# A change to a kernel

A Trainium2 kernel in raw Bass. Each change is traced through the code before it is run; then its result is given, and at the end why.

## The inputs

From the reference program:

~~~python
kernel_name = 'mk_adj_resnorm_d4_adj_r2_2fde83'
~~~

The reference program's inputs, by name, type and shape:

~~~text
x: float32 [16, 512, 128]
adj: float32 [512, 512]
L0_gnn_weight: float32 [128, 128]
L0_gnn_bias: float32 [128]
L1_gnn_w3_w: float32 [128, 256]
L1_gnn_w3_b: float32 [128]
L1_gnn_u3_w: float32 [128, 128]
L1_gnn_u3_b: float32 [128]
L1_gnn_w4_w: float32 [128, 256]
L1_gnn_w4_b: float32 [128]
L1_gnn_w5_w: float32 [128, 256]
L1_gnn_w5_b: float32 [128]
L1_gnn_u5_w: float32 [128, 128]
L1_gnn_u5_b: float32 [128]
L2_gnn_W: float32 [128, 128]
L2_gnn_b: float32 [128]
L3_gnn_W: float32 [2, 128, 128]
L3_gnn_e: float32 [1, 128]
L3_gnn_bias: float32 [128]
~~~

## The kernel

This version passes the check below.

~~~python
from contextlib import ExitStack
import concourse.bass as bass
from concourse import mybir
P = 128
B, N, D = 16, 512, 128
T = N // P
STEPS = 5
EPS_NORM, EPS_LN = 1e-12, 1e-5
NEG = -9000000000000000.0
LOWEST = -3.0e38
COUNT_CAP = 200.0
F32 = mybir.dt.float32
F32R = mybir.dt.float32r
BF16 = mybir.dt.bfloat16
I32 = mybir.dt.int32
ALU = mybir.AluOpType
ACT = mybir.ActivationFunctionType
AX = mybir.AxisListType
L0, L2, L3 = 0, STEPS + 1, STEPS + 2
UNITS = B * (STEPS + 3)
LAST = B * STEPS
AFTER = B * (STEPS + 1)
LOOP_FROM = 2 * B
LOOPS = STEPS - 2
STATE_LAG = 4
LAGS = {"turn": (0, 0), "add": (1, 1), "stats": (6, 1), "shift": (7, 2), "norm": (11, 3), "split": (12, 4), "back": (13, 5)}
RING = 16
SLOTS = UNITS + 2 + LAGS["norm"][1] + 1
def stage(u):
    return u // B
def is_step(u):
    return B <= u < AFTER
def is_inner(u):
    return B <= u < LAST
def turn_lag(u):
    return STATE_LAG if is_step(u) else 2
NORMED = sorted((u for u in range(UNITS) if not is_inner(u)), key=lambda u: (u + turn_lag(u), -u))
SPLIT = [u for u in NORMED if stage(u) != L3]
def norms_at(s, what):
    return [u for u in NORMED if u + turn_lag(u) + LAGS[what][stage(u) != L0] == s]
def shared(n):
    return stage(n) == L0 or n == UNITS - 1 or len(norms_at(n + turn_lag(n) + LAGS["norm"][1], "norm")) == 2
SHARED = [u for u in NORMED if shared(u)]
ADJ_AT = 1
BEFORE_AT = 2
OWNER_AT = 3
CHOSEN_AT = 5
VALUE_AT = 9
WEIGHTS_AT = 13
D_ROW_AT = B + 3
SUM_AT = 3
LATE_AT = 4
EXP_AT = VALUE_AT + 1
EYE_AT = B
L2_ROWS_AT = D_ROW_AT + 1
MIX_MADE_AT = B + 4
W_SELF_AT = 2 * B - 1
L2_AT = L2_ROWS_AT + 6
MIX_AT = AFTER + 5
DIAGONAL_AT = AFTER + 4
def turns_at(s):
    found = []
    if is_inner(s - STATE_LAG):
        found.append(("state", s - STATE_LAG))
    if ADJ_AT <= s < ADJ_AT + T:
        found.append(("adj", s - ADJ_AT))
    if MIX_AT <= s < MIX_AT + T:
        found.append(("mix", s - MIX_AT))
    found += [("back", u) for u in norms_at(s, "split") if stage(u) in (L0, L2)]
    if s == BEFORE_AT:
        found.append(("before", 0))
    if s == OWNER_AT:
        found.append(("owner", 0))
    if WEIGHTS_AT <= s < WEIGHTS_AT + 2:
        found.append(("weights", s - WEIGHTS_AT))
    if CHOSEN_AT <= s < CHOSEN_AT + T:
        found.append(("chosen", s - CHOSEN_AT))
    if VALUE_AT <= s < VALUE_AT + T:
        found.append(("value", s - VALUE_AT))
    if s == D_ROW_AT:
        found.append(("d_row", 0))
    if s == DIAGONAL_AT:
        found.append(("diagonal", 0))
    found += [("result", u) for u in norms_at(s, "turn") if is_step(u)]
    return found
TURNS = [x for s in range(SLOTS) for x in turns_at(s)]
TURN_NO = {x: i for i, x in enumerate(TURNS)}
def read_by_act(turn):
    return turn[0] == "back" and stage(turn[1]) == L0
def reads(k):
    return sum(read_by_act(x) == read_by_act(TURNS[k]) for x in TURNS[:k + 1])
def nth(order, u):
    return order.index(u) + 1
def y_count(u):
    return u + 1 if u < B else u - B * STEPS + 1
def flat(v):
    return v.rearrange("p a n -> p (a n)")
def graph_layers(nc, x, adj, w0, b0, w3, b3, u3, ub3, w4, b4, w5, b5, u5, ub5, w2, b2, wl3, e, bl3, mix_dram, out):
    with ExitStack() as ctx:
        def sb(name, shape, dt=F32):
            return ctx.enter_context(nc.sbuf_tensor(name, shape, dt))
        def sem(name):
            return ctx.enter_context(nc.semaphore(name))
        def bank(name):
            return ctx.enter_context(nc.psum_tensor(name, [P, N], F32))
        res = sb("res", [P, B, T, D])
        nat_hi = sb("nat_hi", [P, B, T, D], F32R)
        nat_lo = sb("nat_lo", [P, B, T, D], F32R)
        feat = sb("feat", [P, B, N])
        adj_hi = sb("adj_hi", [P, T, N], F32R)
        adj_lo = sb("adj_lo", [P, T, N], F32R)
        eye_hi = sb("eye_hi", [P, T, N], F32R)
        eye_lo = sb("eye_lo", [P, T, N], F32R)
        later = sb("later", [P, T, N])
        with nc.sbuf_tensor("rows", [P, T, N], F32) as rows:
            pass
        with ExitStack() as again:
            def part(name, dt):
                return again.enter_context(nc.sbuf_tensor(name, [P, N], dt))
            feat_hi, feat_lo, reset_hi, reset_lo = (part(n, F32R) for n in ("feat_hi", "feat_lo", "reset_hi", "reset_lo"))
        diag_m, diag_row = (sb(n, [P, N]) for n in ("diag_m", "diag_row"))
        self_hi, self_lo = (sb(n, [P, N], F32R) for n in ("self_hi", "self_lo"))
        agg_hi = sb("agg_hi", [P, 2, N], F32R)
        agg_lo = sb("agg_lo", [P, 2, N], F32R)
        gate_r = sb("gate_r", [P, 2, N])
        gate_z = sb("gate_z", [P, 2, N])
        cand = sb("cand", [P, 2, N])
        W_R, W_ZR, W_H, W_L2, U_GATE, U_CAND, W_L0, W_L3 = range(8)
        W_SELF = W_L0
        w_hi = sb("w_hi", [P, 8, D], F32R)
        w_lo = sb("w_lo", [P, 8, D], F32R)
        w_self = sb("w_self", [P, D])
        ident = sb("ident", [P, P])
        ones = sb("ones", [P, P])
        B_L0, B_R, B_Z, B_H, B_L2, B_L3 = range(6)
        bias = sb("bias", [P, 6])
        neg = sb("neg", [P, 1])
        cap = sb("cap", [P, 1])
        half = sb("half", [P, T])
        length = sb("length", [P, 4, T])
        stats = sb("stats", [P, 4, T, 6])
        mean_var = sb("mean_var", [P, RING, T, 2])
        rstd = sb("rstd", [P, RING, T])
        shift = sb("shift", [P, RING, T])
        e_last = sb("e_last", [P, 1])
        e_col = sb("e_col", [P, 1])
        row_sum, row_d, row_max, exp_sum, exp_inv, diag = (sb(n, [P, T]) for n in
                                                          ("row_sum", "row_d", "row_max", "exp_sum", "exp_inv", "diag"))
        before, upto, kcol = (sb(n, [P, 1]) for n in ("before", "upto", "kcol"))
        kcol_int = sb("kcol_int", [P, 1], I32)
        def as_bf16(a, b):
            return flat(feat[:, a:b, :]).bitcast(BF16)
        count = as_bf16(4, 6)
        mask = as_bf16(6, 8)
        late = mask
        chosen = feat[:, 8:12, :]
        mix = feat[:, 12:16, :]
        diag_d = feat[:, 10, :]
        d_row = feat[:, 11, :]
        kk_int = feat[:, 0, 0:P].bitcast(I32)
        kk = feat[:, 0, P:2 * P]
        owner = feat[:, 1, 0:P]
        tri = feat[:, 2, P:P + P // 2].bitcast(BF16)
        raw = flat(gate_z[:, :, :])
        RAW_W3, RAW_W4, RAW_W5, RAW_U3, RAW_U5 = 0, 2 * D, 4 * D, 6 * D, 7 * D
        raw0, raw_l3, raw2 = (cand[:, 0, i * D:(i + 1) * D] for i in range(3))
        bias_raw = cand[:, 0, 3 * D:3 * D + 5]
        folded = cand[:, 1, 0:3 * D].rearrange("p (a d) -> p a d", a=3)
        square_out = cand[:, 1, 3 * D:4 * D]
        owner_t = raw0
        owner_b = raw_l3[:, 0:P // 2].bitcast(BF16)
        agg_ps = [bank(f"agg_ps{i}") for i in range(2)]
        gate_ps = [bank(f"gate_ps{i}") for i in range(2)]
        cand_ps = [bank(f"cand_ps{i}") for i in range(2)]
        turn_ps = [bank(f"turn_ps{i}") for i in range(2)]
        prep_ps = agg_ps + gate_ps
        first_in, param_in, stored = sem("first_in"), sem("param_in"), sem("stored")
        adj_in = [sem(f"adj_in{t}") for t in range(T)]
        x_in = [sem(f"x_in{b}") for b in range(B)]
        const_made, consts = sem("const_made"), 6
        chain_dve, chain_pool = sem("chain_dve"), sem("chain_pool")
        ident_made, eye_turned = sem("ident_made"), sem("eye_turned")
        eye_hi_made, eye_lo_made, eye_made = sem("eye_hi_made"), sem("eye_lo_made"), sem("eye_made")
        w0_hi_made, w0_lo_made = sem("w0_hi_made"), sem("w0_lo_made")
        folded_made, w_hi_made = sem("folded_made"), sem("w_hi_made")
        adj_hi_made = sem("adj_hi_made")
        row_sum_made, row_d_made, diag_d_made, l2_made = sem("row_sum_made"), sem("row_d_made"), sem("diag_d_made"), sem("l2_made")
        mask_made, neg_made, counted, owner_made = sem("mask_made"), sem("neg_made"), sem("counted"), sem("owner_made")
        owner_t_made, late_added = sem("owner_t_made"), sem("late_added")
        max_made, exp_made, mix_made = sem("max_made"), sem("exp_made"), sem("mix_made")
        count_made, diag_apart, diag_in, diag_m_made = sem("count_made"), sem("diag_apart"), sem("diag_in"), sem("diag_m_made")
        mix_stored, mix_loaded = sem("mix_stored"), sem("mix_loaded")
        x_hi_made, x_lo_first, x_lo_rest = sem("x_hi_made"), sem("x_lo_first"), sem("x_lo_rest")
        agg_done, agg_hi_made, agg_lo_made = sem("agg_done"), sem("agg_hi_made"), sem("agg_lo_made")
        gate_done = sem("gate_done")
        z_done, cand_done = sem("z_done"), sem("cand_done")
        feat_hi_made, feat_lo_made = sem("feat_hi_made"), sem("feat_lo_made")
        r_made, y_made = sem("r_made"), sem("y_made")
        reset_made, reset_hi_made, reset_lo_made = sem("reset_made"), sem("reset_hi_made"), sem("reset_lo_made")
        z_made, cand_made = sem("z_made"), sem("cand_made")
        diff_made, move_made, state_made = sem("diff_made"), sem("move_made"), sem("state_made")
        turned, by_rows = sem("turned"), sem("by_rows")
        turn_read, turn_read_act, rows_read = sem("turn_read"), sem("turn_read_act"), sem("rows_read")
        state_hi_made = sem("state_hi_made")
        squared, length_made, shift_made = sem("squared"), sem("length_made"), sem("shift_made")
        added, statted, aggregated = sem("added"), sem("statted"), sem("aggregated")
        stats_made, rstd_made = sem("stats_made"), sem("rstd_made")
        normed, normed_act = sem("normed"), sem("normed_act")
        split_hi_made, split_lo_made = sem("split_hi_made"), sem("split_lo_made")
        self_hi_made, self_lo_made = sem("self_hi_made"), sem("self_lo_made")
        w_self_hi_made, w_self_lo_made = sem("w_self_hi_made"), sem("w_self_lo_made")
        l2_hi_made, l2_lo_made, mix_hi_made = sem("l2_hi_made"), sem("l2_lo_made"), sem("mix_hi_made")
        def wait_normed(eng, u):
            if shared(u):
                eng.wait_ge(normed, nth(SHARED, u))
            eng.wait_ge(normed_act, nth(NORMED, u))
        def run(eng, slot):
            for s in range(LOOP_FROM):
                slot(s, lambda v: v)
            with eng.Fori(0, LOOPS * B, B) as done:
                for s in range(LOOP_FROM, LOOP_FROM + B):
                    slot(s, lambda v: v + done)
            for s in range(LOOP_FROM + LOOPS * B, SLOTS):
                slot(s, lambda v: v)
        block = ctx.enter_context(nc.Block())
        @block.sync
        def _(sp):
            def col(v):
                return v.rearrange("(d o) -> d o", o=1)
            def load_x(b):
                sp.dma_start(res[:, b, :, :], x[b].rearrange("(p t) d -> p t d", t=T)).then_inc(x_in[b], 16)
            for t in range(T):
                sp.dma_start(rows[:, t, :], adj.rearrange("(p t) m -> t p m", t=T)[t]).then_inc(adj_in[t], 16)
            load_x(0)
            sp.dma_start(raw0, w0).then_inc(first_in, 16)
            sp.dma_start(raw_l3, wl3[1]).then_inc(first_in, 16)
            sp.dma_start(bias[:, B_L0:B_L0 + 1], col(b0)).then_inc(first_in, 16)
            for b in range(1, 4):
                load_x(b)
            for src, at in ((w3, RAW_W3), (w4, RAW_W4), (w5, RAW_W5)):
                sp.dma_start(raw[:, at:at + 2 * D], src).then_inc(param_in, 16)
            sp.dma_start(raw[:, RAW_U3:RAW_U3 + D], u3).then_inc(param_in, 16)
            sp.dma_start(raw[:, RAW_U5:RAW_U5 + D], u5).then_inc(param_in, 16)
            load_x(4)
            sp.dma_start(raw2, w2).then_inc(param_in, 16)
            sp.dma_start(w_self[:, :], wl3[0]).then_inc(param_in, 16)
            sp.dma_start(bias[:, B_L2:B_L2 + 1], col(b2)).then_inc(param_in, 16)
            sp.dma_start(bias[:, B_L3:B_L3 + 1], col(bl3)).then_inc(param_in, 16)
            for i, v in enumerate((b3, b4, b5, ub3, ub5)):
                sp.dma_start(bias_raw[:, i:i + 1], col(v)).then_inc(param_in, 16)
            sp.dma_start(e_col[:, :], e.rearrange("o k -> k o")).then_inc(param_in, 16)
            sp.dma_start(e_last[:, :], e[0:1, P - 1:P].to_broadcast([P, 1])).then_inc(param_in, 16)
            for b in range(5, B):
                load_x(b)
            sp.wait_ge(mix_made, T)
            sp.dma_start(mix_dram.rearrange("(p t) m -> p t m", t=T), mix).then_inc(mix_stored, 16)
            sp.wait_ge(mix_stored, 16)
            sp.wait_ge(l2_lo_made, T)
            sp.dma_start(later[:, :, :], mix_dram.rearrange("(p t) m -> p t m", t=T)).then_inc(mix_loaded, 16)
            sp.dma_start(diag[:, :], mix_dram.rearrange("n m -> (n m)")[0:N * N:N + 1]
                         .rearrange("(p t) -> p t", t=T), allow_slow_non_contiguous=True).then_inc(diag_in, 16)
            for u in range(UNITS - B, UNITS):
                wait_normed(sp, u)
                sp.dma_start(out[u % B].rearrange("(p t) d -> p t d", t=T), res[:, u % B, :, :]).then_inc(stored, 16)
            sp.wait_ge(stored, 16 * B)
        PARAMS = 16 * 16
        @block.scalar
        def _(act):
            act.wait_ge(x_in[0], 16)
            act.activation(nat_hi[:, 0, :, :], res[:, 0, :, :], ACT.Copy).then_inc(x_hi_made, 1)
            for k in range(T):
                act.wait_ge(eye_turned, k + 1)
                act.activation(eye_hi[:, k, :], prep_ps[k][:, :], ACT.Copy).then_inc(eye_hi_made, 1)
            act.wait_ge(first_in, 48)
            act.activation(w_hi[:, W_L0:W_L3 + 1, :], cand[:, 0, 0:2 * D].rearrange("p (a d) -> p a d", d=D),
                           ACT.Copy).then_inc(w0_hi_made, 1)
            for b in range(1, 3):
                act.wait_ge(x_in[b], 16)
                act.activation(nat_hi[:, b, :, :], res[:, b, :, :], ACT.Copy).then_inc(x_hi_made, 1)
            def norm(n, first, end):
                i = NORMED.index(n)
                act.wait_ge(rstd_made, i + 1)
                act.wait_ge(shift_made, i + 1)
                for t in range(first, end):
                    last = act.activation(res[:, n % B, t, :], res[:, n % B, t, :], ACT.Identity,
                                          scale=rstd[:, i % RING, t:t + 1], bias=shift[:, i % RING, t:t + 1])
                if end == T:
                    last.then_inc(normed_act, 1)
            def slot(s, ahead):
                u = s - 2
                if is_step(u):
                    act.wait_ge(z_done, ahead(u - B + 1))
                    if u >= B + 2:
                        act.wait_ge(move_made, ahead(u - B - 1))
                    act.activation(gate_z[:, u % 2, :], gate_ps[u % 2][:, :], ACT.Sigmoid,
                                   bias=bias[:, B_Z:B_Z + 1]).then_inc(z_made, 1)
                for n in norms_at(s, "split"):
                    if stage(n) != L3:
                        wait_normed(act, n)
                        act.activation(nat_hi[:, n % B, :, :], res[:, n % B, :, :], ACT.Copy).then_inc(split_hi_made, 1)
                for n in norms_at(s, "back"):
                    if stage(n) == L0:
                        k = TURN_NO["back", n]
                        act.wait_ge(turned, k + 1)
                        if n in (4, 6, 8, 10, 12):
                            act.wait_ge(turned, TURN_NO["chosen", T - 1] + 1)
                        if n == 6:
                            act.wait_ge(late_added, T)
                        if n == 8:
                            act.wait_ge(turned, TURN_NO["value", T - 1] + 1)
                        if n == 10:
                            act.wait_ge(l2_made, T)
                        if n == 12:
                            act.wait_ge(mix_stored, 16)
                        act.activation(feat[:, n, :], turn_ps[k % 2][:, :], ACT.Copy).then_inc(turn_read_act, 1)
                for n in norms_at(s, "norm"):
                    if stage(n) == L0:
                        norm(n, T // 2, T)
                if s < UNITS:
                    act.wait_ge(agg_done, ahead(s + 1))
                    if s >= 2:
                        act.wait_ge(gate_done, ahead(s - 1))
                    act.activation(agg_hi[:, s % 2, :], agg_ps[s % 2][:, :], ACT.Copy).then_inc(agg_hi_made, 1)
                u = s - 2
                if is_step(u):
                    act.wait_ge(cand_done, ahead(u - B + 1))
                    if u >= B + 2:
                        act.wait_ge(state_made, ahead(u - B - 1))
                    act.activation(cand[:, u % 2, :], cand_ps[u % 2][:, :], ACT.Tanh,
                                   bias=bias[:, B_H:B_H + 1]).then_inc(cand_made, 1)
                for n in norms_at(s, "norm"):
                    if not shared(n):
                        norm(n, 0, T // 2)
                u = s - 1
                if 0 <= u < UNITS:
                    act.wait_ge(gate_done, ahead(u + 1))
                    if is_step(u - 2):
                        act.wait_ge(reset_lo_made, ahead(u - 2 - B + 1))
                    elif u >= 2:
                        act.wait_ge(by_rows, y_count(u - 2))
                if is_step(u):
                    act.activation(gate_r[:, u % 2, :], gate_ps[u % 2][:, :], ACT.Sigmoid,
                                   bias=bias[:, B_R:B_R + 1]).then_inc(r_made, 1)
                elif 0 <= u < UNITS:
                    at = {L0: B_L0, L2: B_L2, L3: B_L3}[stage(u)]
                    act.activation(gate_r[:, u % 2, :], gate_ps[u % 2][:, :], ACT.Identity,
                                   bias=bias[:, at:at + 1]).then_inc(y_made, 1)
                if is_step(s):
                    if s == B:
                        act.wait_ge(turned, TURN_NO["adj", T - 1] + 1)
                    if s > B:
                        act.wait_ge(gate_done, ahead(s))
                    act.wait_ge(turn_read_act, min(s - B + 1, B) if s < 2 * B else B)
                    if s >= 2 * B:
                        act.wait_ge(state_made, ahead(s - 2 * B + 1))
                    act.activation(feat_hi[:, :], feat[:, s % B, :], ACT.Copy).then_inc(feat_hi_made, 1)
                elif UNITS - B <= s < UNITS:
                    act.wait_ge(turn_read, reads(TURN_NO["back", s - B]))
                    act.wait_ge(gate_done, s)
                    act.activation(self_hi[:, :], feat[:, s % B, :], ACT.Copy).then_inc(self_hi_made, 1)
                if s == W_SELF_AT:
                    act.activation(w_hi[:, W_SELF, :], w_self[:, :], ACT.Copy).then_inc(w_self_hi_made, 1)
                u = s - 1
                if is_step(u):
                    act.wait_ge(reset_made, ahead(u - B + 1))
                    if u > B:
                        act.wait_ge(cand_done, ahead(u - B))
                    act.activation(reset_hi[:, :], gate_r[:, u % 2, :], ACT.Copy).then_inc(reset_hi_made, 1)
                u = s - STATE_LAG
                if is_inner(u):
                    k = TURN_NO["state", u]
                    act.wait_ge(turned, ahead(k + 1))
                    act.wait_ge(agg_done, ahead(u + 1))
                    act.activation(nat_hi[:, u % B, :, :], turn_ps[k % 2][:, :].rearrange("p (t d) -> p t d", t=T),
                                   ACT.Copy).then_inc(state_hi_made, 1)
                for n in norms_at(s, "norm"):
                    if stage(n) != L0:
                        norm(n, T // 2, T)
                for n in norms_at(s, "turn"):
                    if stage(n) == L0:
                        act.wait_ge(by_rows, n + 1)
                        for t in range(T):
                            if n or t:
                                act.wait_ge(squared, T * n + t)
                            act.activation(square_out, cand_ps[n % 2][:, t * D:(t + 1) * D], ACT.Square,
                                           accum_out=length[:, n % 4, t:t + 1]).then_inc(squared, 1)
                if s + 3 < B:
                    act.wait_ge(x_in[s + 3], 16)
                    act.activation(nat_hi[:, s + 3, :, :], res[:, s + 3, :, :], ACT.Copy).then_inc(x_hi_made, 1)
                k = s - ADJ_AT
                if 0 <= k < T:
                    n = TURN_NO["adj", k]
                    act.wait_ge(turned, n + 1)
                    act.activation(adj_hi[:, k, :], turn_ps[n % 2][:, :], ACT.Copy).then_inc(adj_hi_made, 1)
                k = s - SUM_AT
                if 0 <= k < T:
                    act.wait_ge(adj_in[k], 16)
                    if k:
                        act.wait_ge(row_sum_made, k)
                    act.activation(feat[:, 3, :], rows[:, k, :], ACT.Copy, accum_out=row_sum[:, k:k + 1]).then_inc(row_sum_made, 1)
                if s == 1:
                    act.wait_ge(mask_made, T)
                    act.wait_ge(const_made, consts)
                    act.activation(flat(mix), mask, ACT.Identity, scale=-NEG, bias=neg[:, 0:1]).then_inc(neg_made, 1)
                k = s - WEIGHTS_AT
                if 0 <= k < 2:
                    n = TURN_NO["weights", k]
                    act.wait_ge(turned, n + 1)
                    w = slice(0, 4) if k == 0 else slice(4, 6)
                    cols = 4 * D if k == 0 else 2 * D
                    act.activation(w_hi[:, w, :], turn_ps[n % 2][:, 0:cols].rearrange("p (a d) -> p a d", d=D),
                                   ACT.Copy).then_inc(w_hi_made, 1)
                k = s - EXP_AT
                if 0 <= k < T:
                    act.wait_ge(max_made, k + 1)
                    act.activation(mix[:, k, :], mix[:, k, :], ACT.Exp, bias=row_max[:, k:k + 1],
                                   accum_out=exp_sum[:, k:k + 1]).then_inc(exp_made, 1)
                if s == EXP_AT + T:
                    act.activation(e_last[:, :], neg[:, :], ACT.Sigmoid)
                k = s - L2_AT
                if 0 <= k < T:
                    act.wait_ge(agg_done, B)
                    act.wait_ge(l2_made, k + 1)
                    act.activation(eye_hi[:, k, :], later[:, k, :], ACT.Copy,
                                   scale=row_d[:, k:k + 1]).then_inc(l2_hi_made, 1)
                k = s - MIX_AT
                if 0 <= k < T:
                    n = TURN_NO["mix", k]
                    act.wait_ge(turned, n + 1)
                    act.wait_ge(agg_done, AFTER)
                    act.activation(adj_hi[:, k, :], turn_ps[n % 2][:, :], ACT.Copy).then_inc(mix_hi_made, 1)
            run(act, slot)
        @block.gpsimd
        def _(pool):
            steps = [0]
            def link(ins):
                steps[0] += 1
                ins.then_inc(chain_pool, 1)
                pool.wait_ge(chain_pool, steps[0])
            link(pool.memset(ident[:, :], 1.0))
            pool.affine_select(ident[:, :], ident[:, :], pattern=[[-1, P]], compare_op=ALU.is_equal, fill=0.0,
                               base=0, channel_multiplier=1).then_inc(ident_made, 1)
            link(pool.memset(ones[:, :], 1.0))
            pool.affine_select(tri, ones[:, :], pattern=[[1, P]], compare_op=ALU.is_gt, fill=0.0,
                               base=0, channel_multiplier=-1).then_inc(const_made, 1)
            pool.memset(neg[:, :], NEG).then_inc(const_made, 1)
            pool.memset(cap[:, :], COUNT_CAP).then_inc(const_made, 1)
            pool.memset(half[:, :], -0.5).then_inc(const_made, 1)
            pool.iota(kk_int, [[1, P]], base=1, channel_multiplier=0).then_inc(const_made, 1)
            pool.iota(kcol_int[:, :], [[1, 1]], base=1, channel_multiplier=1).then_inc(const_made, 1)
            pool.wait_ge(const_made, consts)
            def x_lo(b):
                pool.wait_ge(x_hi_made, b + 1)
                pool.tensor_tensor(nat_lo[:, b, :, :], res[:, b, :, :], nat_hi[:, b, :, :].bitcast(F32),
                                   ALU.subtract).then_inc(x_lo_rest, 1)
            x_lo(2)
            def slot(s, ahead):
                u = s - 2
                if is_step(u):
                    pool.wait_ge(move_made, ahead(u - B + 1))
                    pool.tensor_tensor(feat[:, u % B, :], feat[:, u % B, :], cand[:, u % 2, :],
                                       ALU.add).then_inc(state_made, 1)
                if s + 3 < B:
                    x_lo(s + 3)
                if s == 2:
                    pool.wait_ge(param_in, PARAMS)
                    for i, at in enumerate((RAW_W4, RAW_W3, RAW_W5)):
                        link(pool.tensor_tensor(folded[:, i, :], raw[:, at:at + D], raw[:, at + D:at + 2 * D], ALU.add))
                    for i, a, b in ((B_R, 1, 3), (B_Z, 0, 3), (B_H, 2, 4)):
                        pool.tensor_tensor(bias[:, i:i + 1], bias_raw[:, a:a + 1], bias_raw[:, b:b + 1], ALU.add)
                    pool.tensor_tensor(folded[:, 1, :], folded[:, 1, :], folded[:, 0, :], ALU.subtract).then_inc(folded_made, 1)
                for n in norms_at(s, "split"):
                    if stage(n) != L3:
                        pool.wait_ge(split_hi_made, nth(SPLIT, n))
                        pool.tensor_tensor(nat_lo[:, n % B, :, :], res[:, n % B, :, :],
                                           nat_hi[:, n % B, :, :].bitcast(F32), ALU.subtract).then_inc(split_lo_made, 1)
                for n in norms_at(s, "turn"):
                    if stage(n) == L0:
                        r = length[:, n % 4, :]
                        pool.wait_ge(squared, T * (n + 1))
                        link(pool.tensor_scalar(r, r, EPS_NORM ** 2, None, ALU.max))
                        pool.tensor_tensor(r, r, half[:, :], ALU.pow).then_inc(length_made, 1)
                for n in norms_at(s, "stats"):
                    i = NORMED.index(n)
                    pool.wait_ge(stats_made, i + 1)
                    pool.tensor_tensor(rstd[:, i % RING, :], mean_var[:, i % RING, :, 1], half[:, :],
                                       ALU.pow).then_inc(rstd_made, 1)
                k = s - L2_ROWS_AT
                if 0 <= k < T:
                    pool.wait_ge(turn_read, reads(TURN_NO["d_row", 0]))
                    pool.tensor_tensor(later[:, k, :], later[:, k, :], d_row, ALU.mult).then_inc(l2_made, 1)
                k = s - EYE_AT
                if 0 <= k < T:
                    pool.wait_ge(eye_lo_made, T)
                    pool.tensor_tensor(later[:, k, :], eye_hi[:, k, :].bitcast(F32), eye_lo[:, k, :].bitcast(F32),
                                       ALU.add).then_inc(eye_made, 1)
                if s == SUM_AT + T:
                    pool.wait_ge(row_sum_made, T)
                    link(pool.tensor_scalar(row_sum[:, :], row_sum[:, :], 1.0, None, ALU.add))
                    pool.tensor_tensor(row_d[:, :], row_sum[:, :], half[:, :], ALU.pow).then_inc(row_d_made, 1)
                if s == LAST:
                    pool.wait_ge(mix_loaded, 16)
                    pool.affine_select(later[:, :, :], later[:, :, :], pattern=[[-1, T], [1, N]],
                                       compare_op=ALU.not_equal, fill=0.0, base=0,
                                       channel_multiplier=-T).then_inc(diag_apart, 1)
            run(pool, slot)
        @block.vector
        def _(dve):
            steps = [0]
            def link(ins):
                steps[0] += 1
                ins.then_inc(chain_dve, 1)
                dve.wait_ge(chain_dve, steps[0])
            def x_lo(b):
                dve.wait_ge(x_hi_made, b + 1)
                dve.tensor_tensor(nat_lo[:, b, :, :], res[:, b, :, :], nat_hi[:, b, :, :].bitcast(F32),
                                  ALU.subtract).then_inc(x_lo_first, 1)
            for t in range(T):
                dve.wait_ge(adj_in[t], 16)
                dve.tensor_scalar(mask[:, t * N:(t + 1) * N], rows[:, t, :], 0.0, None, ALU.is_gt).then_inc(mask_made, 1)
            x_lo(0)
            for k in range(T):
                dve.wait_ge(eye_hi_made, k + 1)
                dve.tensor_tensor(eye_lo[:, k, :], prep_ps[k][:, :], eye_hi[:, k, :].bitcast(F32),
                                  ALU.subtract).then_inc(eye_lo_made, 1)
            dve.wait_ge(w0_hi_made, 1)
            dve.tensor_tensor(w_lo[:, W_L0:W_L3 + 1, :], cand[:, 0, 0:2 * D].rearrange("p (a d) -> p a d", d=D),
                              w_hi[:, W_L0:W_L3 + 1, :].bitcast(F32), ALU.subtract).then_inc(w0_lo_made, 1)
            x_lo(1)
            def slot(s, ahead):
                def turn_of(*key):
                    dve.wait_ge(turned, TURN_NO[key] + 1)
                    return turn_ps[TURN_NO[key] % 2]
                for n in norms_at(s, "back"):
                    if stage(n) == L2:
                        if n == AFTER:
                            dve.wait_ge(turn_read, reads(TURN_NO["diagonal", 0]))
                        dve.tensor_tensor(feat[:, n % B, :], turn_of("back", n)[:, :], diag_row[:, :],
                                          ALU.mult).then_inc(turn_read, 1)
                if s == BEFORE_AT + 1:
                    link(dve.tensor_copy(kk, kk_int))
                    link(dve.tensor_copy(kcol[:, :], kcol_int[:, :]))
                    dve.tensor_copy(before[:, :], turn_of("before", 0)[:, 0:1]).then_inc(turn_read, 1)
                    dve.wait_ge(turn_read, reads(TURN_NO["before", 0]))
                    link(dve.tensor_tensor(upto[:, :], before[:, :], count[:, T * N - 1:T * N], ALU.add))
                    link(dve.tensor_scalar(owner, kk, before[:, 0:1], None, ALU.is_gt))
                    link(dve.scalar_tensor_tensor(out=owner, in0=kk, scalar=upto[:, 0:1], in1=owner,
                                                  op0=ALU.is_le, op1=ALU.mult))
                    dve.tensor_copy(owner_b, owner).then_inc(owner_made, 1)
                    dve.tensor_scalar(count, count, before[:, 0:1], None, ALU.add).then_inc(count_made, 1)
                    dve.wait_ge(count_made, 1)
                    dve.tensor_tensor(count, count, mask, ALU.mult).then_inc(count_made, 1)
                if s == OWNER_AT + 1:
                    dve.tensor_copy(owner_t, turn_of("owner", 0)[:, 0:P]).then_inc(turn_read, 1)
                    dve.wait_ge(neg_made, 1)
                    dve.wait_ge(count_made, 2)
                    dve.tensor_scalar(late, count, float(P), None, ALU.is_gt).then_inc(owner_t_made, 1)
                k = s - WEIGHTS_AT - 1
                if 0 <= k < 2:
                    ps = turn_of("weights", k)
                    w = slice(0, 4) if k == 0 else slice(4, 6)
                    cols = 4 * D if k == 0 else 2 * D
                    dve.wait_ge(w_hi_made, k + 1)
                    dve.tensor_tensor(w_lo[:, w, :], ps[:, 0:cols].rearrange("p (a d) -> p a d", d=D),
                                      w_hi[:, w, :].bitcast(F32), ALU.subtract).then_inc(turn_read, 1)
                k = s - CHOSEN_AT - 1
                if 0 <= k < T:
                    dve.tensor_scalar(chosen[:, k, :], turn_of("chosen", k)[:, :], kcol[:, 0:1], e_col[:, 0:1],
                                      ALU.is_equal, ALU.mult).then_inc(turn_read, 1)
                k = s - VALUE_AT - 1
                if 0 <= k < T:
                    dve.wait_ge(late_added, k + 1)
                    dve.tensor_tensor_reduce(out=mix[:, k, :], in0=mix[:, k, :], in1=turn_of("value", k)[:, :],
                                             scale=1.0, scalar=LOWEST, op0=ALU.add, op1=ALU.max,
                                             accum_out=row_max[:, k:k + 1]).then_inc(turn_read, 1)
                    dve.wait_ge(turn_read, reads(TURN_NO["value", k]))
                    dve.tensor_scalar(row_max[:, k:k + 1], row_max[:, k:k + 1], -1.0, None, ALU.mult).then_inc(max_made, 1)
                if s == D_ROW_AT + 1:
                    dve.tensor_copy(d_row, turn_of("d_row", 0)[:, :]).then_inc(turn_read, 1)
                    dve.wait_ge(turn_read, reads(TURN_NO["d_row", 0]))
                if s == DIAGONAL_AT + 1:
                    dve.tensor_copy(diag_row[:, :], turn_of("diagonal", 0)[:, :]).then_inc(turn_read, 1)
                for n in norms_at(s, "add"):
                    i, b = NORMED.index(n), n % B
                    if stage(n) == L0:
                        dve.wait_ge(length_made, n + 1)
                        for t in range(T):
                            last = dve.scalar_tensor_tensor(
                                out=res[:, b, t, :], in0=cand_ps[n % 2][:, t * D:(t + 1) * D],
                                scalar=length[:, n % 4, t:t + 1], in1=res[:, b, t, :], op0=ALU.mult, op1=ALU.add)
                        last.then_inc(rows_read, 1)
                    else:
                        if is_step(n):
                            k = TURN_NO["result", n]
                            dve.wait_ge(turned, k + 1)
                            ps, read = turn_ps[k % 2], turn_read
                        else:
                            dve.wait_ge(by_rows, y_count(n))
                            ps, read = cand_ps[n % 2], rows_read
                        dve.tensor_tensor(res[:, b, :, :], ps[:, :].rearrange("p (t d) -> p t d", t=T),
                                          res[:, b, :, :], ALU.add).then_inc(read, 1)
                for n in norms_at(s, "norm"):
                    if shared(n):
                        i = NORMED.index(n)
                        dve.wait_ge(rstd_made, i + 1)
                        for t in range(T // 2):
                            last = dve.tensor_scalar(res[:, n % B, t, :], res[:, n % B, t, :],
                                                     mean_var[:, i % RING, t, 0:1], rstd[:, i % RING, t:t + 1],
                                                     ALU.subtract, ALU.mult)
                        last.then_inc(normed, 1)
                if s < UNITS:
                    dve.wait_ge(agg_hi_made, ahead(s + 1))
                    dve.tensor_tensor(agg_lo[:, s % 2, :], agg_ps[s % 2][:, :], agg_hi[:, s % 2, :].bitcast(F32),
                                      ALU.subtract).then_inc(agg_lo_made, 1)
                u = s - 2
                if is_step(u):
                    dve.wait_ge(cand_made, ahead(u - B + 1))
                    dve.tensor_tensor(cand[:, u % 2, :], cand[:, u % 2, :], feat[:, u % B, :],
                                      ALU.subtract).then_inc(diff_made, 1)
                    dve.wait_ge(diff_made, ahead(u - B + 1))
                    dve.wait_ge(z_made, ahead(u - B + 1))
                    dve.tensor_tensor(cand[:, u % 2, :], cand[:, u % 2, :], gate_z[:, u % 2, :],
                                      ALU.mult).then_inc(move_made, 1)
                u = s - 1
                if is_step(u):
                    dve.wait_ge(r_made, ahead(u - B + 1))
                    dve.tensor_tensor(gate_r[:, u % 2, :], gate_r[:, u % 2, :], feat[:, u % B, :],
                                      ALU.mult).then_inc(reset_made, 1)
                if is_step(s):
                    dve.wait_ge(feat_hi_made, ahead(s - B + 1))
                    dve.tensor_tensor(feat_lo[:, :], feat[:, s % B, :], feat_hi[:, :].bitcast(F32),
                                      ALU.subtract).then_inc(feat_lo_made, 1)
                if s == W_SELF_AT:
                    dve.wait_ge(w_self_hi_made, 1)
                    dve.tensor_tensor(w_lo[:, W_SELF, :], w_self[:, :], w_hi[:, W_SELF, :].bitcast(F32),
                                      ALU.subtract).then_inc(w_self_lo_made, 1)
                u = s - 1
                if is_step(u):
                    dve.wait_ge(reset_hi_made, ahead(u - B + 1))
                    dve.tensor_tensor(reset_lo[:, :], gate_r[:, u % 2, :], reset_hi[:, :].bitcast(F32),
                                      ALU.subtract).then_inc(reset_lo_made, 1)
                u = s - STATE_LAG
                if is_inner(u):
                    dve.wait_ge(state_hi_made, ahead(u - B + 1))
                    dve.tensor_tensor(nat_lo[:, u % B, :, :],
                                      turn_ps[TURN_NO["state", u] % 2][:, :].rearrange("p (t d) -> p t d", t=T),
                                      nat_hi[:, u % B, :, :].bitcast(F32), ALU.subtract).then_inc(turn_read, 1)
                for n in norms_at(s, "stats"):
                    i, b = NORMED.index(n), n % B
                    if is_step(n):
                        dve.wait_ge(turn_read, reads(TURN_NO["result", n]))
                    else:
                        dve.wait_ge(rows_read, y_count(n))
                    for t in range(T):
                        last = dve.bn_stats(stats[:, i % 4, t, :], res[:, b, t, :])
                    last.then_inc(statted, 1)
                    dve.wait_ge(statted, i + 1)
                    for t in range(T):
                        last = dve.bn_aggr(mean_var[:, i % RING, t, :], stats[:, i % 4, t, :])
                    last.then_inc(aggregated, 1)
                    dve.wait_ge(aggregated, i + 1)
                    dve.tensor_scalar(mean_var[:, i % RING, :, 1], mean_var[:, i % RING, :, 1], EPS_LN, None,
                                      ALU.add).then_inc(stats_made, 1)
                if UNITS - B <= s < UNITS:
                    dve.wait_ge(self_hi_made, s - (UNITS - B) + 1)
                    dve.tensor_tensor(self_lo[:, :], feat[:, s % B, :], self_hi[:, :].bitcast(F32),
                                      ALU.subtract).then_inc(self_lo_made, 1)
                for n in norms_at(s, "shift"):
                    i = NORMED.index(n)
                    dve.wait_ge(rstd_made, i + 1)
                    dve.scalar_tensor_tensor(out=shift[:, i % RING, :], in0=mean_var[:, i % RING, :, 0], scalar=-1.0,
                                             in1=rstd[:, i % RING, :], op0=ALU.mult, op1=ALU.mult).then_inc(shift_made, 1)
                k = s - ADJ_AT
                if 0 <= k < T:
                    dve.wait_ge(adj_hi_made, k + 1)
                    dve.tensor_tensor(adj_lo[:, k, :], turn_ps[TURN_NO["adj", k] % 2][:, :],
                                      adj_hi[:, k, :].bitcast(F32), ALU.subtract).then_inc(turn_read, 1)
                k = s - MIX_AT
                if 0 <= k < T:
                    dve.wait_ge(mix_hi_made, k + 1)
                    dve.tensor_tensor(adj_lo[:, k, :], turn_ps[TURN_NO["mix", k] % 2][:, :],
                                      adj_hi[:, k, :].bitcast(F32), ALU.subtract).then_inc(turn_read, 1)
                if s == 0:
                    dve.wait_ge(const_made, consts)
                    dve.wait_ge(mask_made, T)
                    dve.tensor_tensor_scan(count, mask, cap[:, 0:1].to_broadcast([P, T * N]), 0.0, ALU.add,
                                           ALU.min).then_inc(counted, 1)
                k = s - LATE_AT
                if 0 <= k < T:
                    dve.wait_ge(owner_t_made, 1)
                    dve.scalar_tensor_tensor(out=mix[:, k, :], in0=late[:, k * N:(k + 1) * N], scalar=e_last[:, 0:1],
                                             in1=mix[:, k, :], op0=ALU.mult, op1=ALU.add).then_inc(late_added, 1)
                if s == D_ROW_AT - 1:
                    dve.wait_ge(row_d_made, 1)
                    dve.wait_ge(turned, TURN_NO["value", T - 1] + 1)
                    for t in range(T):
                        last = dve.tensor_scalar(diag_d[:, t * P:(t + 1) * P], ident[:, :], row_d[:, t:t + 1], None, ALU.mult)
                    last.then_inc(diag_d_made, 1)
                k = s - MIX_MADE_AT
                if 0 <= k < T:
                    dve.wait_ge(exp_made, k + 1)
                    link(dve.reciprocal(exp_inv[:, k:k + 1], exp_sum[:, k:k + 1]))
                    dve.tensor_scalar(mix[:, k, :], mix[:, k, :], exp_inv[:, k:k + 1], None, ALU.mult).then_inc(mix_made, 1)
                k = s - L2_AT
                if 0 <= k < T:
                    dve.wait_ge(l2_hi_made, k + 1)
                    dve.scalar_tensor_tensor(out=eye_lo[:, k, :], in0=later[:, k, :], scalar=row_d[:, k:k + 1],
                                             in1=eye_hi[:, k, :].bitcast(F32), op0=ALU.mult,
                                             op1=ALU.subtract).then_inc(l2_lo_made, 1)
                if s == DIAGONAL_AT - 1:
                    dve.wait_ge(diag_in, 16)
                    dve.wait_ge(gate_done, AFTER)
                    dve.wait_ge(cand_done, AFTER - B)
                    for t in range(T):
                        last = dve.tensor_scalar(diag_m[:, t * P:(t + 1) * P], ident[:, :], diag[:, t:t + 1], None, ALU.mult)
                    last.then_inc(diag_m_made, 1)
            run(dve, slot)
        @block.tensor
        def _(pe):
            pe.wait_ge(ident_made, 1)
            def turn_rows(to, m, k):
                for t in range(T):
                    last = pe.transpose(to[:, t * P:(t + 1) * P], m[:, t, k:k + T * (P - 1) + 1:T], ident[:, :])
                return last
            for t in range(T):
                pe.wait_ge(adj_in[t], 16)
                for k in range(T):
                    block = prep_ps[k][:, t * P:(t + 1) * P]
                    last = pe.transpose(block, rows[:, t, k:k + T * (P - 1) + 1:T], ident[:, :])
                    if k == t:
                        last = pe.matmul(block, ident[:, :], ident[:, :], start=False, stop=True,
                                         skip_group_check=True)
                    if t == T - 1:
                        last.then_inc(eye_turned, 1)
            def product(ps, w, hi, lo, start, stop):
                pe.matmul(ps, w_hi[:, w, :], hi, start=start, stop=False, skip_group_check=True)
                pe.matmul(ps, w_lo[:, w, :], hi, start=False, stop=False, skip_group_check=True)
                return pe.matmul(ps, w_hi[:, w, :], lo, start=False, stop=stop, skip_group_check=True)
            def candidate(u, ahead):
                if u >= B + 2:
                    pe.wait_ge(cand_made, ahead(u - 2 - B + 1))
                else:
                    pe.wait_ge(rows_read, u - 2 + 1)
                product(cand_ps[u % 2][:, :], W_H, agg_hi[:, u % 2, :], agg_lo[:, u % 2, :], True, False)
            def slot(s, ahead):
                if s < UNITS:
                    if s < B:
                        if s < 2:
                            pe.wait_ge(x_lo_first, s + 1)
                        else:
                            pe.wait_ge(x_lo_rest, s - 1)
                    elif 2 * B <= s < AFTER:
                        pe.wait_ge(turn_read, ahead(reads(TURN_NO["state", s - B])))
                    else:
                        pe.wait_ge(split_lo_made, nth(SPLIT, s - B))
                    if s >= 2:
                        pe.wait_ge(agg_lo_made, ahead(s - 1))
                    if s == B:
                        pe.wait_ge(turn_read, reads(TURN_NO["adj", T - 1]))
                    if s == AFTER:
                        pe.wait_ge(l2_lo_made, T)
                    if s == AFTER + B:
                        pe.wait_ge(turn_read, reads(TURN_NO["mix", T - 1]))
                    m_hi, m_lo = (adj_hi, adj_lo) if is_step(s) or stage(s) == L3 else (eye_hi, eye_lo)
                    b, ps = s % B, agg_ps[s % 2][:, :]
                    for k in range(T):
                        if s == 0:
                            pe.wait_ge(eye_lo_made, k + 1)
                        pe.matmul(ps, nat_hi[:, b, k, :], m_hi[:, k, :], start=(k == 0), stop=False)
                        pe.matmul(ps, nat_hi[:, b, k, :], m_lo[:, k, :], start=False, stop=False)
                        last = pe.matmul(ps, nat_lo[:, b, k, :], m_hi[:, k, :], start=False, stop=(k == T - 1))
                    last.then_inc(agg_done, 1)
                u = s - 2
                if is_step(u):
                    pe.wait_ge(reset_lo_made, ahead(u - B + 1))
                    product(cand_ps[u % 2][:, :], U_CAND, reset_hi[:, :], reset_lo[:, :], False, True).then_inc(cand_done, 1)
                u = s - 1
                if 0 <= u < UNITS:
                    if is_step(u - 2):
                        pe.wait_ge(z_made, ahead(u - 2 - B + 1))
                    elif u >= 2:
                        pe.wait_ge(y_made, y_count(u - 2))
                gate = gate_ps[u % 2][:, :]
                parts = agg_hi[:, u % 2, :], agg_lo[:, u % 2, :]
                if is_step(u):
                    if u == B:
                        pe.wait_ge(turn_read, reads(TURN_NO["weights", 1]))
                    pe.wait_ge(feat_lo_made, ahead(u - B + 1))
                    product(gate, U_GATE, feat_hi[:, :], feat_lo[:, :], True, False)
                    pe.wait_ge(agg_lo_made, ahead(u + 1))
                    product(gate, W_R, *parts, False, True).then_inc(gate_done, 1)
                    if u >= B + 2:
                        candidate(u, ahead)
                elif 0 <= u < UNITS:
                    w = {L0: W_L0, L2: W_L2, L3: W_L3}[stage(u)]
                    if u == 0:
                        pe.wait_ge(w0_lo_made, 1)
                    if stage(u) == L3:
                        pe.wait_ge(w_self_lo_made, 1)
                        pe.wait_ge(self_lo_made, u - (UNITS - B) + 1)
                        product(gate, W_SELF, self_hi[:, :], self_lo[:, :], True, False)
                    pe.wait_ge(agg_lo_made, u + 1)
                    product(gate, w, *parts, stage(u) != L3, True).then_inc(gate_done, 1)
                u = s - 2
                if 0 <= u < UNITS and not is_step(u):
                    if is_step(u - 2):
                        pe.wait_ge(cand_made, u - 2 - B + 1)
                    elif u >= 2:
                        pe.wait_ge(rows_read, y_count(u - 2))
                    pe.wait_ge(y_made, y_count(u))
                    for t in range(T):
                        last = pe.transpose(cand_ps[u % 2][:, t * P:(t + 1) * P], gate_r[:, u % 2, t * P:(t + 1) * P],
                                            ident[:, :])
                    last.then_inc(by_rows, 1)
                for kind, i in turns_at(s):
                    k = TURN_NO[kind, i]
                    to = turn_ps[k % 2]
                    if k >= 2:
                        if read_by_act(TURNS[k - 2]):
                            pe.wait_ge(turn_read_act, reads(k - 2))
                        if k - 1 > sum(map(read_by_act, TURNS[:k - 1])):
                            pe.wait_ge(turn_read, ahead(sum(not read_by_act(x) for x in TURNS[:k - 1])))
                    if kind in ("state", "result"):
                        pe.wait_ge(state_made, ahead(i - B + 1))
                        for t in range(T):
                            last = pe.transpose(to[:, t * P:(t + 1) * P], feat[:, i % B, t * P:(t + 1) * P], ident[:, :])
                    elif kind == "back":
                        wait_normed(pe, i)
                        for t in range(T):
                            last = pe.transpose(to[:, t * P:(t + 1) * P], res[:, i % B, t, :], ident[:, :])
                    elif kind == "adj":
                        last = turn_rows(to, rows, i)
                    elif kind == "mix":
                        pe.wait_ge(diag_apart, 1)
                        last = turn_rows(to, later, i)
                    elif kind == "before":
                        pe.wait_ge(counted, 1)
                        last = pe.matmul(to[:, 0:1], tri, count[:, T * N - 1:T * N], start=True, stop=True)
                    elif kind == "owner":
                        pe.wait_ge(owner_made, 1)
                        last = pe.transpose(to[:, 0:P], owner, ident[:, :])
                    elif kind == "weights" and i == 0:
                        pe.wait_ge(folded_made, 1)
                        for j in range(3):
                            pe.transpose(to[:, j * D:(j + 1) * D], folded[:, j, :], ident[:, :])
                        last = pe.transpose(to[:, 3 * D:4 * D], raw2, ident[:, :])
                    elif kind == "weights":
                        pe.transpose(to[:, 0:D], raw[:, RAW_U3:RAW_U3 + D], ident[:, :])
                        last = pe.transpose(to[:, D:2 * D], raw[:, RAW_U5:RAW_U5 + D], ident[:, :])
                    elif kind == "chosen":
                        pe.wait_ge(count_made, 2)
                        last = pe.matmul(to[:, :], owner_b, count[:, i * N:(i + 1) * N], start=True, stop=True)
                    elif kind == "value":
                        pe.wait_ge(turn_read, reads(TURN_NO["chosen", i]))
                        last = pe.matmul(to[:, :], owner_t, chosen[:, i, :], start=True, stop=True)
                    elif kind == "d_row":
                        pe.wait_ge(diag_d_made, 1)
                        last = pe.matmul(to[:, :], ones[:, :], diag_d, start=True, stop=True)
                    elif kind == "diagonal":
                        pe.wait_ge(diag_m_made, 1)
                        last = pe.matmul(to[:, :], ones[:, :], diag_m[:, :], start=True, stop=True)
                    last.then_inc(turned, 1)
                u = s - 1
                if B <= u < B + 2:
                    candidate(u, ahead)
                if is_step(u):
                    pe.wait_ge(r_made, ahead(u - B + 1))
                    product(gate, W_ZR, *parts, False, True).then_inc(z_done, 1)
            run(pe, slot)
_INS = ['x', 'adj', 'L0_gnn_weight', 'L0_gnn_bias', 'L1_gnn_w3_w', 'L1_gnn_w3_b', 'L1_gnn_u3_w', 'L1_gnn_u3_b',
        'L1_gnn_w4_w', 'L1_gnn_w4_b', 'L1_gnn_w5_w', 'L1_gnn_w5_b', 'L1_gnn_u5_w', 'L1_gnn_u5_b', 'L2_gnn_W',
        'L2_gnn_b', 'L3_gnn_W', 'L3_gnn_e', 'L3_gnn_bias']
def kernel(**inputs):
    import numpy as np
    import concourse.bacc as bacc
    from concourse.bass_utils import run_bass_kernel_spmd
    nc = bacc.Bacc("TRN2", target_bir_lowering=False, num_devices=1)
    arrays, args = {}, []
    for name in _INS:
        a = np.ascontiguousarray(inputs[name])
        arrays[f"in_{name}"] = a
        args.append(nc.dram_tensor(f"in_{name}", a.shape, mybir.dt.from_np(a.dtype), kind="ExternalInput").ap())
    args.append(nc.dram_tensor("mix_rows", (N, N), F32, kind="Internal").ap())
    args.append(nc.dram_tensor("out", (B, N, D), F32, kind="ExternalOutput").ap())
    graph_layers(nc, *args)
    r = run_bass_kernel_spmd(nc, [arrays], core_ids=[0])
    return r.results[0]["out"]
~~~

## The check

Each version is built for the chip and then run in the instruction-level simulator with its race detector on. The run must end, and the outputs must be finite and agree with the reference within bounds. A version can fail by a data race, a semaphore race, a deadlock, NaN or inf, wrong values, a read of memory that it has not written, or a refusal by the build. The simulator fills memory that was never written with NaN and refuses most reads of bytes that still belong to an earlier tile. The race detector takes semaphore waits and drains, with what follows from them, as order. Queue order serves between TensorE's matmuls and transposes, except in the row-tile case below; on another engine it does not order a compute instruction's write after an earlier compute instruction's read, whatever the distance. It also counts as data races, when nothing orders them, two engines on one PSUM bank and 32-partition quadrant, reads included; two matmuls from different row tiles of one tiling mode into one bank and quadrant; and two Pool instructions in which different Q7 cores both read or both write the same 16 partitions, the cores being counted from each operand's start partition. A wait on an engine's compute instruction covers its earlier compute instructions. Most reads of SBUF or PSUM bytes last written under another tensor's name are refused, padding included.

## Change 1, to the kernel above

~~~diff
--- before.py
+++ after.py
@@ -15,7 +15,6 @@
 I32 = mybir.dt.int32
 ALU = mybir.AluOpType
 ACT = mybir.ActivationFunctionType
-AX = mybir.AxisListType
 L0, L2, L3 = 0, STEPS + 1, STEPS + 2
 UNITS = B * (STEPS + 3)
 LAST = B * STEPS
@@ -23,7 +22,8 @@
 LOOP_FROM = 2 * B
 LOOPS = STEPS - 2
 STATE_LAG = 4
-LAGS = {"turn": (0, 0), "add": (1, 1), "stats": (6, 1), "shift": (7, 2), "norm": (11, 3), "split": (12, 4), "back": (13, 5)}
+LAGS = {"turn": (0, 0), "add": (1, 1), "stats": (6, 1), "shift": (7, 2), "norm": (11, 3), "split": (12, 4),
+        "back": (13, 5)}
 RING = 16
 SLOTS = UNITS + 2 + LAGS["norm"][1] + 1
 def stage(u):
@@ -56,7 +56,7 @@
 MIX_MADE_AT = B + 4
 W_SELF_AT = 2 * B - 1
 L2_AT = L2_ROWS_AT + 6
-MIX_AT = AFTER + 5
+MIX_AT = AFTER + 9
 DIAGONAL_AT = AFTER + 4
 def turns_at(s):
     found = []
@@ -203,7 +203,7 @@
         turn_read, turn_read_act, rows_read = sem("turn_read"), sem("turn_read_act"), sem("rows_read")
         state_hi_made = sem("state_hi_made")
         squared, length_made, shift_made = sem("squared"), sem("length_made"), sem("shift_made")
-        added, statted, aggregated = sem("added"), sem("statted"), sem("aggregated")
+        statted, aggregated = sem("statted"), sem("aggregated")
         stats_made, rstd_made = sem("stats_made"), sem("rstd_made")
         normed, normed_act = sem("normed"), sem("normed_act")
         split_hi_made, split_lo_made = sem("split_hi_made"), sem("split_lo_made")
~~~

### Trace

1. The hunks in order.
 - `AX = mybir.AxisListType` is removed.
 - `LAGS` is rewrapped over two lines with the same pairs.
 - `MIX_AT` goes from `AFTER + 5` to `AFTER + 9`. It reaches `turns_at`, `TURNS`, `TURN_NO`, the ACT and DVE mix blocks, `turn_ps`, `adj_hi`, `adj_lo`, `later`, `turned`, `turn_read` and `mix_hi_made`.
 - The semaphore `added` is dropped from its tuple.

2. Names. Does any line still use `AX` or `added`? No reduction in the kernel takes an axis from `AX`. The only related uses are `late_added`, a separate semaphore, and the key `"add"`. `statted` and `aggregated` are still unpacked from two calls. Both removals are inert, and so is the rewrap.

3. Numbers. B=16, AFTER=96, UNITS=128, SLOTS=134. The mix turns move from slots 101..104 to 105..108. The loop covers slots 32..79, and the mix slots lie in the straight tail, where `ahead` is the identity. `result` turns sit at 84..99 and the diagonal at 100. L2 `back` turns are at u+6, so 102..117. All loop state turns precede the change, so their numbers and bank parity stand.

4. New turn order: 102 back96, 103 back97, 104 back98, 105 mix0 back99, 106 mix1 back100, 107 mix2 back101, 108 mix3 back102, 109 back103. Could the shared `turn_read` count be incremented in another order? DVE in slot s first reads the back of slot s-1 (`norms_at(s, "back")` is u+7), then at its end reads mix of slot s. Slot 105 reads back98 then mix0; slot 106 reads back99 then mix1; slot 109 reads back102. That is exactly `TURNS` order, so each count names the turn intended.

5. Banks. Mix0 reuses the bank of back97. PE waits `turn_read` for `TURNS[:k - 1]`, which includes back97, read in DVE slot 104. Mix1 reuses mix0's bank and back99 reuses back98's. In a mix turn ACT reads first, then DVE after `mix_hi_made`, and `turn_read` follows DVE, so PE's wait covers both readers. No two engines share a turn bank at once.

6. Deadlock. PE mix1 in slot 106 needs DVE's mix0 in slot 105, which needs ACT's copy at the end of slot 105.
 - ACT slot 105 needs `agg_done` 106, `gate_done` for u=104 and `turned` for mix0, all issued by PE in slot 105 or before.
 - PE in slot 106 ahead of the turn needs `rows_read` for u=102, given by the DVE add at slot 105, and `y_made` for u=104, given in ACT slot 105 before its mix block.
 - DVE slot 105 adds n=102 with `by_rows` from PE slot 104.
 - Back100 then needs back99, which DVE reads at the start of slot 106.
 
 No edge returns to a later PE instruction. Slots 107 and 108 repeat this, and back103 in slot 109 needs back102, read at the start of DVE slot 109 once DVE has finished mix3 in slot 108.

7. Source. Is `later` intact four slots longer? Pool's `affine_select` at slot 80 increments `diag_apart`, and PE waits on it. The later eye, d_row and L2 work finished in the first 32 slots. The temporary tensors that follow `later` in the allocation were taken after it, so `diag_m`, `diag_row` and the self tiles lie elsewhere. Nothing writes `later` after slot 80.

8. Destination. `adj_hi` is rewritten in ACT slots 105..108 after `agg_done` 96, which covers the last step aggregation at slot 95. L2 uses `eye_hi` and `eye_lo`, as `is_step(s) or stage(s) == L3` is false for 96..111. `adj_lo` is written after `mix_hi_made`, hence after the same wait. At s == 112 PE waits `turn_read` of mix3, incremented in DVE slot 108. That slot needs nothing from PE slot 112, so the values are ready and the wait can be met.

9. Other consumers of turn counts. `if n == AFTER` waits for the diagonal read at DVE slot 101, before back96 at slot 103, in order. ACT's self copy at s=112..127 waits `reads` of back96..back111. DVE reads these at 103..118, with the count recomputed from `TURNS`: back96 needs fewer reads than before, since no mix precedes it, and its DVE increment sits at that same position. `feat` of that unit is therefore written.

10. Weighing. The riskiest new access is the `adj_hi`/`adj_lo` overwrite close to L3, closed by `pe.wait_ge(turn_read, reads(TURN_NO["mix", T - 1]))` at slot 112. The interleaving of mix with back is closed by matching PE and DVE order. No fault was found, and a pass is forecast.

Verdict before the run: it passes the check (chance of passing: 96 in 100).

### Result

The version passed the check.

## Why change 1 passed

A near version deadlocked:

~~~text
DeadlockException: Deadlock detected!
simulate(): machine quiescent with 37 timeline(s) still parked — deadlock:
  core 0 I-1530: parked on SemWait { wait: SyncWait { sync_type: semaphore, id: 184, ant_name: Some("shift_made"), wait_mode: sem_ge_imm, wait_value: Some(17), wait_reg: None }, receive_overhead_ns: 8 }
  core 0 I-2730: parked on SemWait { wait: SyncWait { sync_type: semaphore, id: 188, ant_name: Some("stats_made"), wait_mode: sem_ge_imm, wait_value: Some(18), wait_reg: None }, receive_overhead_ns: 35 }
[cut]
~~~

From that version to this one:

~~~diff
--- before.py
+++ after.py
@@ -16,5 +16,4 @@
 ALU = mybir.AluOpType
 ACT = mybir.ActivationFunctionType
-AX = mybir.AxisListType
 L0, L2, L3 = 0, STEPS + 1, STEPS + 2
 UNITS = B * (STEPS + 3)
@@ -24,5 +23,6 @@
 LOOPS = STEPS - 2
 STATE_LAG = 4
-LAGS = {"turn": (0, 0), "add": (1, 1), "stats": (6, 1), "shift": (7, 2), "norm": (11, 2), "split": (12, 3), "back": (13, 4)}
+LAGS = {"turn": (0, 0), "add": (1, 1), "stats": (6, 1), "shift": (7, 2), "norm": (11, 3), "split": (12, 4),
+        "back": (13, 5)}
 RING = 16
 SLOTS = UNITS + 2 + LAGS["norm"][1] + 1
@@ -57,5 +57,5 @@
 W_SELF_AT = 2 * B - 1
 L2_AT = L2_ROWS_AT + 6
-MIX_AT = AFTER + 5
+MIX_AT = AFTER + 9
 DIAGONAL_AT = AFTER + 4
 def turns_at(s):
@@ -204,5 +204,5 @@
         state_hi_made = sem("state_hi_made")
         squared, length_made, shift_made = sem("squared"), sem("length_made"), sem("shift_made")
-        added, statted, aggregated = sem("added"), sem("statted"), sem("aggregated")
+        statted, aggregated = sem("statted"), sem("aggregated")
         stats_made, rstd_made = sem("stats_made"), sem("rstd_made")
         normed, normed_act = sem("normed"), sem("normed_act")
~~~

The near version's `LAGS` put `"norm"` at lag 2, the same slot as `"shift"`. Entry 17 of `NORMED` is u=80, whose turn slot is 84, so both fell in slot 86. There ACT runs `norm(n, 0, T // 2)` (80 is not shared), whose `act.wait_ge(shift_made, i + 1)` asks for 17. That stands ahead of ACT's own `r_made` increment for u=85.

DVE reaches the shift of 80 only after `dve.wait_ge(r_made, ahead(u - B + 1))` for that same u, so each waits on the other. Pool's `stats_made` wait for 18 is u=81, whose stats DVE would also run later in slot 86. The message prints both values. The pairing with `r_made` is read from the code, because the list is cut.

Here `"norm": (11, 3)` puts the norm of 80 in slot 87, while DVE computes its shift in slot 86 and Pool its `rstd` in slot 85. No ACT wait then needs a DVE instruction that stands behind ACT's own later work. The deciding rule is from the code: each engine runs its waits in program order.

Change 1 only rewraps that line. Its real move, `MIX_AT = AFTER + 9`, holds because PE issues and DVE reads the turns in one order, and L3 waits for mix3's read.

On a chip. No chip run of this version is shown, and a pass in the simulator leaves that open.

The trace in hindsight. The forecast was right. Steps 4 and 5 decide it: matching turn order and the two-back bank wait. Step 8 closes the overwrite of `adj_hi` and `adj_lo`. Step 6 is false in "back103 in slot 109 needs back102": the order is mix3, back102, back103, and the wait counts `TURNS[:k - 1]`, so it needs mix3, read in DVE slot 108. The conclusion survives. Step 6 also leaves out ACT's norm waits in slot 105: n=100 needs `shift_made`, given in DVE slot 104. That is the kind of wait on which the near version stopped. The pass settles, for the simulator, that the moved mix turns cause no deadlock and no reported race.

To carry over. When slot lags or turn positions move in a software-pipelined kernel, place the consumer's wait and the producer's increment inside their slots: if both share a slot, check that the producer engine needs, ahead of that increment, nothing the consumer issues after that wait.
